# A change to a kernel

A Trainium2 kernel in raw Bass. Each change is traced through the code before it is run; then its result is given, and at the end why.

## The inputs

The reference program's inputs, by name, type and shape:

~~~text
L0_attn_x: float32 [32, 256, 128]
L0_attn_ln_w: float32 [128]
L0_attn_ln_b: float32 [128]
L0_attn_Wq: float32 [128, 64]
L0_attn_Wk: float32 [128, 64]
L0_attn_Wv: float32 [128, 128]
L0_attn_gk_w1: float32 [128, 16]
L0_attn_gk_w2: float32 [16, 64]
L0_attn_gk_b2: float32 [64]
L0_attn_Wg: float32 [128, 128]
L0_attn_rms_w: float32 [8]
L0_attn_Wo: float32 [128, 128]
L0_attn_W1: float32 [128, 256]
L0_attn_b1: float32 [256]
L0_attn_W2: float32 [256, 128]
L0_attn_b2: float32 [128]
L0_ffn_gate_w: float32 [128, 8]
L0_ffn_gate_b: float32 [8]
L0_ffn_w1: float32 [8, 128, 512]
L0_ffn_b1: float32 [8, 512]
L0_ffn_w2: float32 [8, 512, 128]
L0_ffn_b2: float32 [8, 128]
~~~

## The kernel

This version passes the check below. Parts that the changes do not touch are left out, as marked.

~~~python
from contextlib import ExitStack
import numpy as np
import concourse.bass as bass
from concourse import mybir
ALU = mybir.AluOpType
ACT = mybir.ActivationFunctionType
AX = mybir.AxisListType.X
F32 = mybir.dt.float32
BF16 = mybir.dt.bfloat16
I32 = mybir.dt.int32
U32 = mybir.dt.uint32
P = 128
D = 128
T = 256
B = 32
HEADS, DK, DV = 16, 4, 8
KD = HEADS * DK
LOW = 16
NTOK = B * T
NTILE = NTOK // P
PAIRS = B // 2
W4 = 4 * P
# ... lines 23 to 30 stand in the diff
NOWHERE = 1 << 20
EPS = 1e-5
VL = 4
HALVES = DV // VL
C_ID, C_SEL = 0, P
C_BLK = C_SEL + VL * P
# ... lines 37 to 43 stand in the diff
W_K, W_Q, W_V, W_G, W_Z = 0, KD, 2 * KD, 2 * KD + D, 2 * KD + 2 * D
W_RAW, W_ALL = W_Z, W_Z + KD
B_Z, B_Q, B_K, B_V, B_G = 0, 1, 2, 3, 4
BIASES = B_G + HALVES
PACKED = {"Wk": KD, "Wq": KD, "Wv": D, "Wg": D, "ln_w": 1, "ln_b": 1, "rms_w": HALVES, "gk_b2": 1, "gk_w1": LOW,
          "Wo": HALVES * D}
def constants():
    c = np.zeros((P, C_END), np.float32)
    r = np.arange(P)
    c[:, C_ID:C_ID + P] = np.eye(P)
    for v in range(VL):
        c[:, C_SEL + v * P:C_SEL + (v + 1) * P] = (r[:, None] // DK == r[None] // VL) & (r[None] % VL == v)
# ... lines 56 to 62 stand in the diff
    return c
def token_numbers():
    n, th, b = np.meshgrid(np.arange(PAIRS), np.arange(2), np.arange(2), indexing="ij")
    first = (n * 2 * T + b * T + th * P).reshape(-1)
    return (first[None] + np.arange(P)[:, None]).astype(np.int32)
class Chain:
    def __init__(self, sem, per_item):
        self.sem, self.per, self.n, self.item = sem, per_item, 0, 0
    def start(self, item):
        self.item, self.n = item, 0
    def link(self, ins):
        ins.then_inc(self.sem, 1)
        self.n += 1
        assert self.n <= self.per
    def join(self, eng):
        eng.wait_ge(self.sem, self.item * self.per + self.n)
    def end(self):
        assert self.n == self.per, (self.n, self.per)
def pipeline(eng, items, stages, first, unroll, step, slots=None):
# ... lines 82 to 94 left out
def wait_items(eng, sem, item, back, per=1):
    if isinstance(item, int) and item - back + 1 <= 0:
        return
    eng.wait_ge(sem, (item - (back - 1)) * per)
def need(eng, sem, count):
    if count > 0:
        eng.wait_ge(sem, count)
def hold(eng):
    eng.nop(nofuse=True)
def gla_moe(nc, a, out):
    ctx = ExitStack()
    with ctx:
        def sb(name, shape, dt=F32):
            return ctx.enter_context(nc.sbuf_tensor(name, shape, dt))
        def carve(base, at, shape, dt=F32):
            n = int(np.prod(shape[1:]))
            view = base[:, at:at + n]
            names = "abcd"[:len(shape) - 1]
            view = view if dt == F32 else view.bitcast(dt)
            if len(shape) == 2:
                return view
            return view.rearrange(f"p ({' '.join(names)}) -> p {' '.join(names)}",
                                  **{c: m for c, m in zip(names, shape[1:])})
        def sem(name):
            return ctx.enter_context(nc.semaphore(name))
        bank = [ctx.enter_context(nc.psum_tensor(f"bank{i}", [P, 512], F32)) for i in range(8)]
        regions = nc.dram_tensor("expert_regions", (E * REGION + P, REC), F32, kind="Internal").ap()
        v_dram = nc.dram_tensor("values_by_head", (2, 2, HEADS, DV, T), F32, kind="Internal").ap()
        con = sb("con", [P, C_END])
        ident = con[:, C_ID:C_ID + P]
# ... lines 125 to 131 stand in the diff
        field = {n: packed[:, at:at + w] for (n, w), at in zip(PACKED.items(), starts)}
        gk1 = field["gk_w1"]
# ... lines 134 to 136 left out
        wl1, w1 = sb("wl1", [P, FF]), sb("w1", [P, FF])
        bias = sb("bias", [P, BIASES])
# ... lines 139 to 142 left out
        w1_raw, w2 = sb("w1_raw", [P, FF]), sb("w2", [P, 2, D])
        b1_raw, b1 = sb("b1_raw", [P, 2]), sb("b1", [P, 2])
        b2 = sb("b2", [P, D])
        eps, one = sb("eps", [P, 1]), sb("one", [P, 1])
        gate_w, gate_b = sb("gate_w", [P, E]), sb("gate_b", [P, E])
        upper, ones = sb("upper", [P, P], BF16), sb("ones", [P, P], BF16)
# ... lines 149 to 151 left out
        x_sb = sb("x_sb", [P, NTILE * D])
        h2t = sb("h2t", [P, NTOK])
        st, mv1, rs1, lv1 = sb("st", [P, 4, 6]), sb("mv1", [P, 2, 4, 2]), sb("rs1", [P, 2, 4]), sb("lv1", [P, 4])
        st2, mv2, rs2, lv2 = sb("st2", [P, 4, 6]), sb("mv2", [P, 2, 4, 2]), sb("rs2", [P, 2, 4]), sb("lv2", [P, 4])
        row_buffers = sb("row_buffers", [P, 10 * W4])
# ... lines 157 to 161 left out
        kv, states = sb("kv", [P, 2, DV * T]), sb("states", [P, 2, DV * T])
# ... lines 163 to 165 left out
        w_ld, late_ld, e_ld = sem("weights_loaded"), sem("late_weights_loaded"), sem("experts_loaded")
# ... lines 167 to 171 left out
        t1_done, ht_done = sem("x_transposed"), sem("ht_ready")
        v_done, zq_done, k_done, g_done = (sem(n) for n in ("v_done", "zq_done", "k_done", "g_done"))
        v_sb, v_out = sem("v_evacuated"), sem("v_written")
        v_in = [sem(f"v_replicated{q}") for q in range(2)]
        z_abs_ready, z_exped, z_logged, z_sum, decay_ready = (
            sem(n) for n in ("z_abs_ready", "z_exped", "z_logged", "z_sum", "decay_ready"))
        q_sb, sig_exped, sig_logged, sig_ready, gate_ready = (
            sem(n) for n in ("q_evacuated", "sig_exped", "sig_logged", "sig_ready", "gate_ready"))
        kv_ready, scanned, q_applied = sem("kv_ready"), sem("scanned"), sem("q_applied")
        o_half, o_done, o_squared, o_summed, o_logged, o_rstd = (
            sem(n) for n in ("o_half", "o_done", "o_squared", "o_summed", "o_logged", "o_rstd"))
        o_scaled, o_normed, y_done = sem("o_scaled"), sem("o_normed"), sem("y_done")
        xp_ready, ln2_stats, ln2_var, ln2_log, ln2_rstd, ln2_norm = (
            sem(n) for n in ("xp_ready", "ln2_stats", "ln2_var", "ln2_log", "ln2_rstd", "ln2_norm"))
        t2_done, h2t_done, x_summed = sem("t2_done"), sem("h2t_done"), sem("x_summed")
# ... lines 187 to 199 left out
        late_loads = [(numbers[:, :], a["numbers"]),
                      (w2[:, :, :], a["W2"].rearrange("(m p) d -> p m d", p=P)),
                      (b2[:, :], a["b2"].unsqueeze(0).to_broadcast([P, D])), (gate_w[:, :], a["ffn_gate_w"]),
                      (gate_b[:, :], a["ffn_gate_b"].unsqueeze(0).to_broadcast([P, E]))]
        expert_loads = [(ew1[:, :].rearrange("p (e n) -> p e n", e=E), a["ffn_w1"].rearrange("e d n -> d e n")),
                        (ew2[:, :].rearrange("p (e c d) -> p (e c) d", e=E, c=HC),
# ... lines 206 to 469 stand in the diff
        tab_big = scratch[:, 0:E * NTILE]
        tab_ge = scratch[:, 512:512 + SLOTS * E]
        tab_mul = scratch[:, 1100:1100 + SLOTS * E]
        slot_e, slot_row, slot_start = (sb(n, [P, SLOTS]) for n in ("slot_e", "slot_row", "slot_start"))
        slot_ei, slot_rowi = sb("slot_ei", [P, SLOTS], I32), sb("slot_rowi", [P, SLOTS], I32)
        pad_i = sb("pad_i", [P, E], I32)
        pads_ready, table_ready, padded = sem("pads_ready"), sem("table_ready"), sem("padded")
        dve_tab = Chain(sem("dve_table_chain"), 13)
        at = [0]
# ... lines 479 to 497 left out
        def experts_of(eng):
            known = {}
            def get(k, slot, back):
                key = k - back if isinstance(k, int) else ("body", (slot - FIRST_C) % UNROLL_C - back)
                if key not in known:
                    known[key] = eng.value_load(slot_ei[0:1, bass.ds(k - back, 1)], min_val=0, max_val=E - 1)
                return known[key]
# ... lines 505 to 508 left out
        def stored_before(eng, q, turn):
            if not (isinstance(turn, int) and turn <= 0):
                eng.wait_ge(out_sc[q], turn * 16)
        def phase_c_loads(sp):
            sp.wait_ge(pads_ready, 1)
            sp.wait_ge(pad_ready, 1)
            for e in range(E):
# ... lines 516 to 523 stand in the diff
                if live(0):
                    wait_items(sp, xw_done, k, SLOTS_C)
                    wait_items(sp, xb_done, k, SLOTS_C)
                    row = sp.value_load(slot_rowi[0:1, bass.ds(k, 1)], min_val=0, max_val=E * REGION)
                    sp.dma_start(rc[:, slot % SLOTS_C, :], regions[bass.ds(row, P), :]).then_inc(rc_ld[slot % SLOTS_C], 16)
            pipeline(sp, SLOTS, STAGES_C, FIRST_C, UNROLL_C, step, SLOTS_C)
            for q in range(SLOTS_C):
                sp.wait_ge(out_sc[q], 16 * len(range(q, SLOTS, SLOTS_C)))
        def phase_c_pe(pe):
# ... lines 533 to 535 left out
            def step(k, slot, live, turn):
# ... lines 537 to 568 left out
            def step(k, slot, live, turn):
                if live(5):
                    item, s = k - 5, (slot - 5) % 2
                    act.wait_ge(htt_done, item + 1)
                    wait_items(act, y2_done, item, 2)
                    act.activation(c_ht[:, s, :], bank[4 + s][:, :], ACT.Relu).then_inc(relu_done, 1)
                if live(1):
                    item, s, q = k - 1, (slot - 1) % 2, (slot - 1) % SLOTS_C
                    act.wait_ge(rc_ld[q], turn(1) * 16 + 16)
                    wait_items(act, xwt_done, item, 2)
                    act.activation(c_xw[:, s, :], rc[:, q, 0:D], ACT.Copy, scale=rc[:, q, D:D + 1]).then_inc(xw_done, 1)
                if live(7):
                    item, s = k - 7, (slot - 7) % 4
                    act.wait_ge(c_stats, item + 1)
                    act_c.start(item)
                    act_c.link(act.activation(c_lv[:, s:s + 1], c_mv[:, s, 1:2], ACT.Ln, bias=eps[:, :]))
                    act_c.join(act)
                    act.activation(c_rs[:, s:s + 1], c_lv[:, s:s + 1], ACT.Exp, scale=-0.5).then_inc(c_rstd, 1)
                    act_c.end()
                if live(2):
                    item, s = k - 2, (slot - 2) % 2
                    act.wait_ge(xwt_done, item + 1)
                    wait_items(act, h_done, item, 2)
                    act.activation(c_xwt[:, s, :], bank[s][:, 0:P], ACT.Copy).then_inc(xwt_evac, 1)
# ... lines 593 to 596 left out
            def then(ins):
                c.link(ins)
                c.join(dve)
# ... lines 600 to 656 left out
            def step(k, slot, live, turn):
                if live(1):
                    item, q = k - 1, (slot - 1) % SLOTS_C
                    e = expert(k, slot, 1)
                    pool.wait_ge(rc_ld[q], turn(1) * 16 + 16)
                    wait_items(pool, c_stats, item, SLOTS_C)
                    stored_before(pool, q, turn(1))
                    hold(pool)
                    pool.tensor_copy(c_id[:, q:q + 1], rc[:, q, D + 1:REC].bitcast(I32))
                    pool.tensor_tensor(xb[:, q, :], rc[:, q, 0:D], eb2[:, bass.ds(e * D, D)], ALU.add).then_inc(xb_done, 1)
                if live(7):
                    item, q = k - 7, (slot - 7) % SLOTS_C
                    pool.wait_ge(yn_ready, item + 1)
                    hold(pool)
                    pool.indirect_dma_start(
                        out=out, out_offset=bass.IndirectOffsetOnAxis(ap=c_id[:, q:q + 1].bitcast(U32), axis=0),
                        in_=c_y[:, q, :], in_offset=None, bounds_check=NTOK - 1, oob_is_err=False).then_inc(out_sc[q], 16)
# ... lines 674 to 712 left out
        def _(pe):
# ... lines 714 to 796 left out
            for k in range(PAIRS + STAGES_A - 1):
# ... lines 798 to 814 left out
                    project_v(k)
                if on(3):
# ... lines 817 to 823 stand in the diff
            act.preload_act_table_set("natural_log_exp_and_others")
            act.wait_ge(eps_ready, 2)
            act.wait_ge(w_ld, 16 * len(weight_loads))
            act.wait_ge(setup_dve, 3)
            def rstd_first(i):
                act.wait_ge(ln1_var, i + 1)
                act.activation(lv1[:, :], mv1[:, i % 2, :, 1], ACT.Ln, bias=eps[:, :]).then_inc(ln1_log, 1)
                act.wait_ge(ln1_log, i + 1)
                need(act, ln1_norm, i - 1)
                act.activation(rs1[:, i % 2, :], lv1[:, :], ACT.Exp, scale=-0.5).then_inc(ln1_rstd, 1)
            def rstd_second(i):
                act.wait_ge(ln2_var, i + 1)
                act.activation(lv2[:, :], mv2[:, i % 2, :, 1], ACT.Ln, bias=eps[:, :]).then_inc(ln2_log, 1)
                act.wait_ge(ln2_log, i + 1)
                need(act, ln2_norm, i - 1)
                act.activation(rs2[:, i % 2, :], lv2[:, :], ACT.Exp, scale=-0.5).then_inc(ln2_rstd, 1)
# ... lines 840 to 897 left out
            for k in range(PAIRS + STAGES_A - 1):
# ... lines 899 to 925 left out
                    evacuate_q(k - 1)
                if on(1):
# ... lines 928 to 934 stand in the diff
            dve.memset(eps[:, :], EPS).then_inc(eps_ready, 1)
            dve.memset(one[:, :], 1.0).then_inc(eps_ready, 1)
            dve.memset(pad_record[:, 0:D + 1], 0.0)
            dve.memset(pad_record[:, D + 1:REC].bitcast(I32), NOWHERE).then_inc(pad_ready, 1)
# ... lines 939 to 950 left out
            for b in range(2):
                rows = slice(b * KD, (b + 1) * KD)
# ... lines 953 to 1013 left out
            def gate_of(i):
# ... lines 1015 to 1017 left out
                for w in range(HALVES):
                    ins = dve.scalar_tensor_tensor(gate[:, s, w * T:(w + 1) * T], bank[3][:, w * T:(w + 1) * T],
# ... lines 1020 to 1031 left out
            for k in range(PAIRS + STAGES_A - 1):
# ... lines 1033 to 1048 left out
                if on(2):
                    gate_of(k - 2)
                if on(4):
# ... lines 1052 to 1058 stand in the diff
            def norm_first(i):
                pool.wait_ge(ln1_rstd, i + 1)
                need(pool, t1_done, i - 1)
                pool.tensor_tensor(four(xn[:, i % 2, :]), four(x_sb[:, i * W4:(i + 1) * W4]), per_tile(rs1[:, i % 2, :]),
                                   ALU.mult).then_inc(ln1_norm, 1)
            def norm_second(i):
                pool.wait_ge(ln2_rstd, i + 1)
                need(pool, t2_done, i)
                pool.tensor_tensor(four(xn2[:, :]), four(xp[:, i % 2, :]), per_tile(rs2[:, i % 2, :]),
                                   ALU.mult).then_inc(ln2_norm, 1)
            def apply_q(i, w):
                s = i % 2
                if w == 0:
                    pool.wait_ge(scanned, i + 1)
                    pool.wait_ge(q_sb, i + 1)
# ... lines 1074 to 1076 left out
            def scale_of_heads(i):
# ... lines 1078 to 1080 left out
                pool.tensor_tensor(halves(o_scale[:, :]), halves(gate[:, i % 2, :]),
                                   o_rs[:, :].unsqueeze(1).to_broadcast([P, HALVES, T]), ALU.mult).then_inc(o_scaled, 1)
            def sum_x(i):
                pool.wait_ge(xp_ready, i + 1)
                xs = x_sb[:, i * W4:(i + 1) * W4]
                pool.tensor_tensor(xs, xs, xp[:, i % 2, :], ALU.add).then_inc(x_summed, 1)
            for k in range(PAIRS + STAGES_A - 1):
# ... lines 1088 to 1095 left out
                if on(5):
                    sum_x(k - 5)
                if on(0):
# ... lines 1099 to 1105 stand in the diff
    import concourse.bacc as _bacc
    from concourse import mybir as _mybir
    from concourse.bass_utils import run_bass_kernel_spmd as _run
    arrays = {"con": constants(), "numbers": token_numbers()}
    for name, value in inputs.items():
        v = _np.ascontiguousarray(value)
        key = name.replace("L0_attn_", "").replace("L0_ffn_", "ffn_")
        if key == "x":
            v = v.reshape(NTOK, D)
        elif key in ("ln_w", "ln_b"):
# ... lines 1116 to 1135 left out
~~~

## The check

Each version is built for the chip and then run in the instruction-level simulator with its race detector on. The run must end, and the outputs must be finite and agree with the reference within bounds. A version can fail by a data race, a semaphore race, a deadlock, NaN or inf, wrong values, a read of memory that it has not written, or a refusal by the build. The simulator fills memory that was never written with NaN and refuses most reads of bytes that still belong to an earlier tile. The race detector takes semaphore waits and drains, with what follows from them, as order. Queue order serves between TensorE's matmuls and transposes, except in the row-tile case below; on another engine it does not order a compute instruction's write after an earlier compute instruction's read, whatever the distance. It also counts as data races, when nothing orders them, two engines on one PSUM bank and 32-partition quadrant, reads included; two matmuls from different row tiles of one tiling mode into one bank and quadrant; and two Pool instructions in which different Q7 cores both read or both write the same 16 partitions, the cores being counted from each operand's start partition. A wait on an engine's compute instruction covers its earlier compute instructions. Most reads of SBUF or PSUM bytes last written under another tensor's name are refused, padding included.

## Change 1, to the kernel above

~~~diff
--- before.py
+++ after.py
@@ -23,8 +23,7 @@
 E, H = 8, 512
 HC = H // P
 FF = 2 * D
-GT = 8
-GROUPS = NTILE // GT
+BT = 16
 REC = D + 2
 REGION = NTOK + P
 SLOTS = NTILE + E - 1
@@ -37,7 +36,7 @@
 C_CEN = C_BLK + P
 C_UP = C_CEN + P
 C_REV = C_UP + P
-C_J = C_REV + GT * E
+C_J = C_REV + BT * E
 C_BASE = C_J + SLOTS
 C_128 = C_BASE + E
 C_END = C_128 + NTILE
@@ -56,7 +55,7 @@
     c[:, C_BLK:C_BLK + P] = r[:, None] // VL == r[None] // VL
     c[:, C_CEN:C_CEN + P] = np.eye(P) - 1.0 / D
     c[:, C_UP:C_UP + P] = r[:, None] < r[None]
-    c[:, C_REV:C_REV + GT * E] = np.tile(E - np.arange(E), GT)[None]
+    c[:, C_REV:C_REV + BT * E] = np.tile(E - np.arange(E), BT)[None]
     c[:, C_J:C_J + SLOTS] = np.arange(SLOTS)[None]
     c[:, C_BASE:C_BASE + E] = REGION * np.arange(E)[None]
     c[:, C_128:C_128 + NTILE] = P * np.arange(NTILE)[None]
@@ -125,7 +124,7 @@
         sel_v = con[:, C_SEL:C_SEL + VL * P].rearrange("p (v c) -> p v c", v=VL)
         blk = con[:, C_BLK:C_BLK + P]
         centre = con[:, C_CEN:C_CEN + P]
-        rev = con[:, C_REV:C_REV + GT * E].rearrange("p (g e) -> p g e", e=E)
+        rev = con[:, C_REV:C_REV + BT * E].rearrange("p (g e) -> p g e", e=E)
         numbers = sb("numbers", [P, NTILE], I32)
         packed = sb("packed", [P, sum(PACKED.values())])
         starts = np.cumsum([0] + list(PACKED.values())).tolist()
@@ -206,264 +205,289 @@
                          a["ffn_w2"].rearrange("e (c p) d -> p (e c) d", p=P)),
                         (eb1[:, :], a["ffn_b1"].rearrange("e n -> (e n)").unsqueeze(0).to_broadcast([P, E * H])),
                         (eb2[:, :], a["ffn_b2"].rearrange("e n -> (e n)").unsqueeze(0).to_broadcast([P, E * D]))]
-        STAGES_B = 4
-        def stage_b(step):
-            for k in range(GROUPS + STAGES_B - 1):
-                step(k, k % 2, lambda s: 0 <= k - s < GROUPS, None)
-        GW = GT * P
-        u_t = kv[:, :, :].rearrange("p a b -> p (a b)")[:, 0:4 * 512].rearrange("p (h m n) -> p h m n", h=2, m=2)
-        rows = states[:, :, :].rearrange("p a b -> p (a b)")[:, 0:2 * GW].rearrange("p (s n) -> p s n", s=2)
-        x1t = states[:, :, :].rearrange("p a b -> p (a b)")[:, 2 * GW:3 * GW]
-        rec = carve(row_buffers, 0, [P, 4, GT, REC])
-        st3, mv3, lv3, rs3 = sb("st3", [P, GT, 6]), sb("mv3", [P, 2, GT, 2]), sb("lv3", [P, GT]), sb("rs3", [P, GT])
-        shift3 = sb("shift3", [P, GT])
-        logit, score, key, first_hot, tmp = (sb(n, [P, GT, E]) for n in ("logit", "score", "key", "first_hot", "tmp"))
-        picked = sb("picked", [P, 2, GT, E], BF16)
-        top, total, inv, top1, top2, rev1, rev2, gone, row_f = (
-            sb(n, [P, GT]) for n in ("top", "total", "inv", "top1", "top2", "rev1", "rev2", "gone", "row_f"))
-        row_i = sb("row_i", [P, 2, GT], I32)
+        BATCHES = ((0, 4), (4, 8), (8, 12), (12, 14), (14, 16))
+        ENDS = {hi - 1: q for q, (lo, hi) in enumerate(BATCHES)}
+        LOGITS, CHOICE, ROWS = 2, 3, 4
+        STEPS_B = PAIRS + ROWS
+        def tiles(q):
+            return 4 * (BATCHES[q][1] - BATCHES[q][0])
+        def tiles_before(q, of=None):
+            return sum(tiles(j) for j in range(q) if of is None or j % 2 == of)
+        def batch_at(k, behind):
+            return ENDS.get(k - behind)
+        u_t = kv[:, 0, :].rearrange("p (s m n) -> p s m n", s=2, m=2)
+        over_states = states[:, :, :].rearrange("p a b -> p (a b)")
+        x1t = carve(over_states, 0, [P, 2, W4])
+        rec = carve(row_buffers, 0, [P, 2, BT, REC])
+        rec_i = rec[:, :, :, :].bitcast(I32)
+        logit, score, key, first_hot, tmp = (carve(over_states, 2 * W4 + i * BT * E, [P, BT, E]) for i in range(5))
+        st3, mv3 = sb("st3", [P, 4, 6]), sb("mv3", [P, 2, BT, 2])
+        lv3, rs3, shift3 = sb("lv3", [P, BT]), sb("rs3", [P, 2, BT]), sb("shift3", [P, 2, BT])
+        picked = sb("picked", [P, len(BATCHES), BT + 1, E], BF16)
+        top, total, inv, rev1, rev2, top2, gone, weight, row_f = (
+            sb(n, [P, BT]) for n in ("top", "total", "inv", "rev1", "rev2", "top2", "gone", "weight", "row_f"))
+        row_i = sb("row_i", [P, 2, BT], I32)
         next_row = sb("next_row", [P, E])
+        gate_c = sb("gate_c", [P, E])
         b_added, w1_done, gelu_done, w2_done, r_done = (sem(n) for n in ("b_added", "w1_done", "gelu_done", "w2_done", "r_done"))
-        ln3_stats, ln3_rstd, ln3_norm = sem("ln3_stats"), sem("ln3_rstd"), sem("ln3_norm")
-        t3_done, x1t_evac, logits_done = sem("t3_done"), sem("x1t_evac"), sem("logits_done")
+        ln3_stats, ln3_var, ln3_log, ln3_rstd, ln3_shift, ln3_norm = (
+            sem(n) for n in ("ln3_stats", "ln3_var", "ln3_log", "ln3_rstd", "ln3_shift", "ln3_norm"))
+        t3_done, x1t_evac, logits_done, logits_read = (
+            sem(n) for n in ("t3_done", "x1t_evac", "logits_done", "logits_read"))
+        gate_product, gate_centred = sem("gate_product"), sem("gate_centred")
         shifted, exped, picked_ready, prefix_done, rows_ready = (
             sem(n) for n in ("shifted", "exped", "picked_ready", "prefix_done", "rows_ready"))
-        scattered = [sem(f"scattered{q}") for q in range(4)]
-        ln3_shift = sem("ln3_shift")
-        dve_ln3, act_ln3 = Chain(sem("dve_ln3_chain"), 1), Chain(sem("act_ln3_chain"), 1)
-        dve_shift = Chain(sem("dve_shift_chain"), 2)
-        dve_pick = Chain(sem("dve_pick_chain"), 18)
+        scattered = [sem(f"scattered{q}") for q in range(2)]
+        dve_logit, dve_pick = Chain(sem("dve_logit_chain"), 2), Chain(sem("dve_pick_chain"), 17)
+        weighed = sem("weighed")
         dve_row = Chain(sem("dve_row_chain"), 3)
-        rec_i = rec[:, :, :, :].bitcast(I32)
-        def over_experts(ap):
-            return ap.unsqueeze(2).to_broadcast([P, GT, E])
+        def over_experts(ap, n):
+            return ap.unsqueeze(2).to_broadcast([P, n, E])
         def phase_b_pe(pe):
-            def step(k, slot, live, turn):
-                if k == 0:
-                    pe.wait_ge(late_ld, 16 * len(late_loads))
-                    for read in (v_sb, kv_ready, z_sum, q_sb, gate_ready, o_normed, xp_ready, h2t_done, o_logged, scanned):
-                        pe.wait_ge(read, PAIRS)
-                if live(0):
-                    item = k
-                    for hh in range(2):
-                        if item > 0 and hh == 0:
-                            pe.wait_ge(gelu_done, item * 4)
-                        if item > 2 and hh == 1:
-                            pe.wait_ge(x1t_evac, item - 2)
-                        for m in range(2):
-                            pe.matmul(bank[4 * hh + m][:, :], w1[:, m * P:(m + 1) * P],
-                                      h2t[:, bass.ds(item * GW + hh * 512, 512)],
-                                      start=True, stop=True).then_inc(w1_done, 1)
-                if live(0):
-                    item = k
-                    for hh in range(2):
-                        pe.wait_ge(gelu_done, item * 4 + (2 * hh + 2))
-                        if not (isinstance(item, int) and item == 0):
-                            pe.wait_ge(r_done, item * 2 + (hh - 1))
-                        for g in range(4):
-                            for m in range(2):
-                                ins = pe.matmul(bank[2 + hh][:, g * P:(g + 1) * P],
-                                                u_t[:, hh, m, g * P:(g + 1) * P], w2[:, m, :],
-                                                start=(m == 0), stop=(m == 1))
-                        ins.then_inc(w2_done, 1)
-                if live(2):
-                    item = k - 2
-                    pe.wait_ge(ln3_norm, item + 1)
-                    wait_items(pe, x1t_evac, item, 1)
-                    if live(0):
-                        pe.wait_ge(gelu_done, k * 4 + 4)
-                    for g in range(GT):
-                        ins = pe.transpose(bank[4 + g // 4][:, (g % 4) * P:(g % 4 + 1) * P], rec[:, item % 4, g, 0:D], ident)
-                    ins.then_inc(t3_done, 1)
-                def prefix():
-                    if live(3):
-                        item, s = k - 3, (slot - 3) % 2
-                        pe.wait_ge(picked_ready, item + 1)
-                        wait_items(pe, rows_ready, item, 1)
-                        hot = picked[:, s, :, :].rearrange("p g e -> p (g e)")
-                        pe.matmul(bank[7][:, 0:GT * E], upper[:, :], hot, start=True, stop=False)
-                        for d in range(1, GT):
-                            pe.matmul(bank[7][:, d * E:GT * E], ones[:, :], hot[:, 0:(GT - d) * E], start=False,
-                                      stop=(d == GT - 1))
-                        for g in range(GT):
-                            ins = pe.matmul(bank[7][:, GT * E:GT * E + E], ones[:, :], hot[:, g * E:(g + 1) * E],
-                                            start=(g == 0), stop=(g == GT - 1))
-                        ins.then_inc(prefix_done, 1)
-                def logits():
-                    if live(2):
-                        item = k - 2
-                        pe.wait_ge(x1t_evac, item + 1)
-                        wait_items(pe, shifted, item, 1)
-                        for g in range(GT):
-                            ins = pe.matmul(bank[6][:, g * E:(g + 1) * E], x1t[:, g * P:(g + 1) * P], gate_w[:, :],
-                                            start=True, stop=True)
-                        ins.then_inc(logits_done, 1)
-                for part in (prefix, logits) if live(0) else (logits, prefix):
-                    part()
-            return step
+            pe.wait_ge(late_ld, 16 * len(late_loads))
+            for read in (v_sb, kv_ready, z_sum, q_sb, gate_ready, o_normed, xp_ready, h2t_done, o_logged, scanned):
+                pe.wait_ge(read, PAIRS)
+            pe.matmul(bank[7][:, 0:E], centre, gate_w[:, :], start=True, stop=True).then_inc(gate_product, 1)
+            def first_product(i):
+                need(pe, gelu_done, 2 * (i - 1))
+                for m in range(2):
+                    pe.matmul(bank[2 * (i % 2) + m][:, :], w1[:, m * P:(m + 1) * P], h2t[:, i * W4:(i + 1) * W4],
+                              start=True, stop=True).then_inc(w1_done, 1)
+            def transpose_rows(i):
+                pe.wait_ge(r_done, i + 1)
+                need(pe, x1t_evac, i)
+                for g in range(4):
+                    at = i * W4 + g * P
+                    ins = pe.transpose(bank[5][:, g * P:(g + 1) * P], x_sb[:, at:at + P], ident)
+                ins.then_inc(t3_done, 1)
+            def second_product(i):
+                pe.wait_ge(gelu_done, 2 * (i + 1))
+                need(pe, r_done, i)
+                for g in range(4):
+                    for m in range(2):
+                        ins = pe.matmul(bank[4][:, g * P:(g + 1) * P], u_t[:, i % 2, m, g * P:(g + 1) * P], w2[:, m, :],
+                                        start=(m == 0), stop=(m == 1))
+                ins.then_inc(w2_done, 1)
+            def logits(i):
+                q = next(j for j, (lo, hi) in enumerate(BATCHES) if lo <= i < hi)
+                pe.wait_ge(x1t_evac, i + 1)
+                if i == 0:
+                    pe.wait_ge(gate_centred, 1)
+                need(pe, logits_read, q)
+                for g in range(4):
+                    at = (4 * (i - BATCHES[q][0]) + g) * E
+                    ins = pe.matmul(bank[6][:, at:at + E], x1t[:, i % 2, g * P:(g + 1) * P], gate_c[:, :],
+                                    start=True, stop=True)
+                ins.then_inc(logits_done, 1)
+            def prefix(q):
+                n = tiles(q)
+                pe.wait_ge(picked_ready, q + 1)
+                need(pe, rows_ready, q)
+                hot = picked[:, q, :, :].rearrange("p g e -> p (g e)")
+                pe.matmul(bank[7][:, 0:(n + 1) * E], upper[:, :], hot[:, 0:(n + 1) * E], start=True, stop=False)
+                for d in range(1, n + 1):
+                    ins = pe.matmul(bank[7][:, d * E:(n + 1) * E], ones[:, :], hot[:, 0:(n + 1 - d) * E], start=False,
+                                    stop=(d == n))
+                ins.then_inc(prefix_done, 1)
+            for k in range(STEPS_B):
+                if k < PAIRS:
+                    first_product(k)
+                if 0 <= k - 2 < PAIRS:
+                    transpose_rows(k - 2)
+                if 0 <= k - 1 < PAIRS:
+                    second_product(k - 1)
+                if 0 <= k - 2 < PAIRS:
+                    logits(k - 2)
+                q = batch_at(k, ROWS)
+                if q is not None:
+                    prefix(q)
         def phase_b_act(act):
-            def step(k, slot, live, turn):
-                if k == 0:
-                    act.wait_ge(late_ld, 16 * len(late_loads))
-                    act.wait_ge(scanned, PAIRS)
-                if k == 1:
+            act.wait_ge(late_ld, 16 * len(late_loads))
+            act.wait_ge(scanned, PAIRS)
+            def gelu(i):
+                need(act, w2_done, i - 1)
+                for m in range(2):
+                    act.wait_ge(w1_done, 2 * i + m + 1)
+                    act.activation(u_t[:, i % 2, m, :], bank[2 * (i % 2) + m][:, :], ACT.Gelu,
+                                   bias=b1[:, m:m + 1]).then_inc(gelu_done, 1)
+            def evacuate(i):
+                act.wait_ge(t3_done, i + 1)
+                need(act, logits_done, i - 1)
+                act.activation(x1t[:, i % 2, :], bank[5][:, :], ACT.Copy).then_inc(x1t_evac, 1)
+            def rstd(q):
+                n = tiles(q)
+                act.wait_ge(ln3_var, BATCHES[q][1])
+                need(act, logits_read, q - 1)
+                act.activation(lv3[:, 0:n], mv3[:, q % 2, 0:n, 1], ACT.Ln, bias=eps[:, :]).then_inc(ln3_log, 1)
+                act.wait_ge(ln3_log, q + 1)
+                act.activation(rs3[:, q % 2, 0:n], lv3[:, 0:n], ACT.Exp, scale=-0.5).then_inc(ln3_rstd, 1)
+            def norm_rows(q, part):
+                first = 4 * BATCHES[q][0]
+                act.wait_ge(ln3_shift, q + 1)
+                if q == 0 and part == 0:
                     for read in (t1_done, o_scaled, y_done, x_summed, ln2_norm):
                         act.wait_ge(read, PAIRS)
                     act.wait_ge(v_out, 16 * PAIRS)
-                if 1 < k <= GROUPS:
+                need(act, scattered[q % 2], 16 * tiles_before(q, q % 2))
+                for g in range(4 * part, 4 * part + 4):
+                    at = (first + g) * P
+                    ins = act.activation(rec[:, q % 2, g, 0:D], x_sb[:, at:at + P], ACT.Identity,
+                                         bias=shift3[:, q % 2, g:g + 1], scale=rs3[:, q % 2, g:g + 1])
+                ins.then_inc(ln3_norm, 1)
+            def exps(q):
+                n = tiles(q)
+                act.wait_ge(shifted, q + 1)
+                need(act, weighed, q)
+                act.activation(score[:, 0:n, :], logit[:, 0:n, :], ACT.Exp).then_inc(exped, 1)
+            for k in range(STEPS_B):
+                if k < PAIRS:
+                    gelu(k)
+                if 0 <= k - 2 < PAIRS:
+                    evacuate(k - 2)
+                q = batch_at(k, LOGITS)
+                if q is not None:
                     act.preload_act_table_set("natural_log_exp_and_others")
-                if live(1):
-                    item, s = k - 1, (slot - 1) % 2
-                    act.wait_ge(ln3_stats, item + 1)
-                    act_ln3.start(item)
-                    act_ln3.link(act.activation(lv3[:, :], mv3[:, s, :, 1], ACT.Ln, bias=eps[:, :]))
-                    act_ln3.join(act)
-                    act.activation(rs3[:, :], lv3[:, :], ACT.Exp, scale=-0.5).then_inc(ln3_rstd, 1)
-                    act_ln3.end()
-                if live(3):
-                    act.wait_ge(shifted, (k - 3) + 1)
-                    act.activation(score[:, :, :], logit[:, :, :], ACT.Exp).then_inc(exped, 1)
-                if live(0):
-                    item = k
-                    for hh in range(2):
-                        for m in range(2):
-                            act.wait_ge(w1_done, item * 4 + (2 * hh + m + 1))
-                            if item > 0:
-                                act.wait_ge(w2_done, item * 2 + (hh - 1))
-                            act.activation(u_t[:, hh, m, :], bank[4 * hh + m][:, :], ACT.Gelu,
-                                           bias=b1[:, m:m + 1]).then_inc(gelu_done, 1)
-                    if k == 0:
-                        act.preload_act_table_set("natural_log_exp_and_others")
-                def normed_rows():
-                    if live(1):
-                        item, s, q = k - 1, (slot - 1) % 2, (k - 1) % 4
-                        act.wait_ge(ln3_shift, item + 1)
-                        if item >= 4:
-                            act.wait_ge(scattered[q], 16 * GT * (item // 4))
-                        for g in range(GT):
-                            ins = act.activation(rec[:, q, g, 0:D], rows[:, s, g * P:(g + 1) * P], ACT.Identity,
-                                                 bias=shift3[:, g:g + 1], scale=rs3[:, g:g + 1])
-                        ins.then_inc(ln3_norm, 1)
-                def transposed_rows():
-                    if live(2):
-                        item = k - 2
-                        act.wait_ge(t3_done, item + 1)
-                        wait_items(act, logits_done, item, 1)
-                        act.activation(x1t[:, 0:512], bank[4][:, :], ACT.Copy)
-                        act.activation(x1t[:, 512:1024], bank[5][:, :], ACT.Copy).then_inc(x1t_evac, 1)
-                for part in (normed_rows, transposed_rows) if live(0) else (transposed_rows, normed_rows):
-                    part()
-            return step
+                    rstd(q)
+                    norm_rows(q, 0)
+                    exps(q)
+                    if k + 1 < PAIRS:
+                        act.preload_act_table_set("gelu_and_others")
+                for behind in range(1, 4):
+                    q = batch_at(k, LOGITS + behind)
+                    if q is not None and 4 * behind < tiles(q):
+                        norm_rows(q, behind)
         def phase_b_dve(dve):
-            def step(k, slot, live, turn):
-                if k == 0:
-                    dve.wait_ge(late_ld, 16 * len(late_loads))
-                    dve.wait_ge(o_done, PAIRS)
-                    dve.tensor_copy(next_row[:, :], con[:, C_BASE:C_BASE + E])
-                if live(3):
-                    item = k - 3
-                    dve_shift.start(item)
-                    dve.wait_ge(logits_done, item + 1)
-                    dve_shift.link(dve.tensor_tensor(logit[:, :, :], bank[6][:, 0:GT * E].rearrange("p (g e) -> p g e", e=E),
-                                                     gate_b[:, :].unsqueeze(1).to_broadcast([P, GT, E]), ALU.add))
-                    dve_shift.join(dve)
-                    dve_shift.link(dve.tensor_reduce(top[:, :], logit[:, :, :], AX, ALU.max))
-                    dve_shift.join(dve)
-                    dve.tensor_tensor(logit[:, :, :], logit[:, :, :], over_experts(top[:, :]),
-                                      ALU.subtract).then_inc(shifted, 1)
-                    dve_shift.end()
-                if live(1):
-                    item, s = k - 1, (slot - 1) % 2
-                    dve.wait_ge(ln3_rstd, item + 1)
-                    dve.scalar_tensor_tensor(shift3[:, :], mv3[:, s, :, 0], -1.0, rs3[:, :], ALU.mult,
-                                             ALU.mult).then_inc(ln3_shift, 1)
-                if live(3):
-                    item, s = k - 3, (slot - 3) % 2
-                    c = dve_pick
-                    c.start(item)
-                    def then(ins):
-                        c.link(ins)
-                        c.join(dve)
-                    dve.wait_ge(exped, item + 1)
-                    then(dve.tensor_reduce(total[:, :], score[:, :, :], AX, ALU.add))
-                    then(dve.reciprocal(inv[:, :], total[:, :]))
-                    then(dve.tensor_tensor(score[:, :, :], score[:, :, :], over_experts(inv[:, :]), ALU.mult))
-                    then(dve.tensor_reduce(top1[:, :], score[:, :, :], AX, ALU.max))
-                    then(dve.tensor_tensor(key[:, :, :], score[:, :, :], over_experts(top1[:, :]), ALU.is_equal))
-                    then(dve.tensor_tensor(key[:, :, :], key[:, :, :], rev, ALU.mult))
-                    then(dve.tensor_reduce(rev1[:, :], key[:, :, :], AX, ALU.max))
-                    then(dve.tensor_tensor(first_hot[:, :, :], rev, over_experts(rev1[:, :]), ALU.is_equal))
-                    then(dve.scalar_tensor_tensor(tmp[:, :, :], first_hot[:, :, :], -2.0, score[:, :, :], ALU.mult, ALU.add))
-                    then(dve.tensor_reduce(top2[:, :], tmp[:, :, :], AX, ALU.max))
-                    then(dve.tensor_tensor(key[:, :, :], tmp[:, :, :], over_experts(top2[:, :]), ALU.is_equal))
-                    then(dve.tensor_tensor(key[:, :, :], key[:, :, :], rev, ALU.mult))
-                    then(dve.tensor_reduce(rev2[:, :], key[:, :, :], AX, ALU.max))
-                    then(dve.tensor_scalar(gone[:, :], top2[:, :], 0.0, float(E), ALU.is_le, ALU.mult))
-                    then(dve.tensor_tensor(rev2[:, :], rev2[:, :], gone[:, :], ALU.add))
-                    then(dve.tensor_tensor(rev1[:, :], rev1[:, :], rev2[:, :], ALU.min))
-                    dve.tensor_tensor(picked[:, s, :, :], rev, over_experts(rev1[:, :]), ALU.is_equal).then_inc(picked_ready, 1)
-                    dve.wait_ge(picked_ready, item + 1)
-                    then(dve.tensor_tensor(tmp[:, :, :], score[:, :, :], picked[:, s, :, :], ALU.mult))
-                    then(dve.tensor_reduce(rec[:, item % 4, :, D], tmp[:, :, :], AX, ALU.add))
-                    hold(dve)
-                    dve.tensor_copy(rec_i[:, item % 4, :, D + 1], numbers[:, bass.ds(item * GT, GT)])
-                    c.end()
-                if live(0):
-                    item, s = k, slot % 2
-                    dve.wait_ge(b_added, item + 1)
-                    wait_items(dve, ln3_norm, item, 2)
-                    for hh in range(2):
-                        dve.wait_ge(w2_done, item * 2 + (hh + 1))
-                        dve.tensor_tensor(rows[:, s, hh * 512:(hh + 1) * 512], bank[2 + hh][:, :],
-                                          x_sb[:, bass.ds(item * GW + hh * 512, 512)], ALU.add).then_inc(r_done, 1)
-                        dve.wait_ge(r_done, item * 2 + hh + 1)
-                        for g in range(4 * hh, 4 * hh + 4):
-                            ins = dve.bn_stats(st3[:, g, :], rows[:, s, g * P:(g + 1) * P])
-                    dve_ln3.start(item)
-                    dve_ln3.link(ins)
-                    dve_ln3.join(dve)
-                    hold(dve)
-                    for g in range(GT):
-                        ins = dve.bn_aggr(mv3[:, s, g, :], st3[:, g, :])
-                    ins.then_inc(ln3_stats, 1)
-                    dve_ln3.end()
-                if live(3):
-                    item, s = k - 3, (slot - 3) % 2
-                    if item >= 2:
-                        dve.wait_ge(scattered[(item - 2) % 4], 16 * GT * ((item - 2) // 4 + 1))
-                    dve_row.start(item)
-                    dve.wait_ge(prefix_done, item + 1)
-                    dve_row.link(dve.tensor_tensor(tmp[:, :, :], bank[7][:, 0:GT * E].rearrange("p (g e) -> p g e", e=E),
-                                                   next_row[:, :].unsqueeze(1).to_broadcast([P, GT, E]), ALU.add))
-                    dve_row.join(dve)
-                    dve_row.link(dve.tensor_tensor(tmp[:, :, :], tmp[:, :, :], picked[:, s, :, :], ALU.mult))
-                    dve_row.join(dve)
-                    dve.tensor_tensor(next_row[:, :], next_row[:, :], bank[7][:, GT * E:GT * E + E], ALU.add)
-                    dve_row.link(dve.tensor_reduce(row_f[:, :], tmp[:, :, :], AX, ALU.add))
-                    dve_row.join(dve)
-                    dve.tensor_copy(row_i[:, s, :], row_f[:, :]).then_inc(rows_ready, 1)
-                    dve_row.end()
-            return step
+            dve.wait_ge(late_ld, 16 * len(late_loads))
+            for read in (o_done, t1_done, o_scaled, y_done, x_summed, ln2_norm):
+                dve.wait_ge(read, PAIRS)
+            dve.wait_ge(v_out, 16 * PAIRS)
+            dve.memset(picked[:, :, :, :], 0.0)
+            dve.tensor_copy(next_row[:, :], con[:, C_BASE:C_BASE + E])
+            dve.wait_ge(gate_product, 1)
+            dve.tensor_copy(gate_c[:, :], bank[7][:, 0:E]).then_inc(gate_centred, 1)
+            def rows_of(i):
+                dve.wait_ge(b_added, i // 2 + 1)
+                dve.wait_ge(w2_done, i + 1)
+                at = i * W4
+                dve.tensor_tensor(x_sb[:, at:at + W4], bank[4][:, :], x_sb[:, at:at + W4], ALU.add).then_inc(r_done, 1)
+                dve.wait_ge(r_done, i + 1)
+                need(dve, ln3_var, i)
+                for g in range(4):
+                    ins = dve.bn_stats(st3[:, g, :], x_sb[:, at + g * P:at + (g + 1) * P])
+                ins.then_inc(ln3_stats, 1)
+            def var_of(i):
+                q = next(j for j, (lo, hi) in enumerate(BATCHES) if lo <= i < hi)
+                dve.wait_ge(ln3_stats, i + 1)
+                need(dve, ln3_rstd, q - 1)
+                need(dve, ln3_shift, q - 1)
+                for g in range(4):
+                    ins = dve.bn_aggr(mv3[:, q % 2, 4 * (i - BATCHES[q][0]) + g, :], st3[:, g, :])
+                ins.then_inc(ln3_var, 1)
+            def logits_of(q):
+                n, c = tiles(q), dve_logit
+                c.start(q)
+                dve.wait_ge(ln3_rstd, q + 1)
+                if q >= 2:
+                    dve.wait_ge(ln3_norm, BATCHES[q - 2][1])
+                dve.scalar_tensor_tensor(shift3[:, q % 2, 0:n], mv3[:, q % 2, 0:n, 0], -1.0, rs3[:, q % 2, 0:n], ALU.mult,
+                                         ALU.mult).then_inc(ln3_shift, 1)
+                dve.wait_ge(logits_done, BATCHES[q][1])
+                need(dve, exped, q)
+                dve.tensor_tensor(logit[:, 0:n, :], bank[6][:, 0:n * E].rearrange("p (g e) -> p g e", e=E),
+                                  over_experts(rs3[:, q % 2, 0:n], n), ALU.mult).then_inc(logits_read, 1)
+                dve.wait_ge(logits_read, q + 1)
+                c.link(dve.tensor_tensor(logit[:, 0:n, :], logit[:, 0:n, :],
+                                         gate_b[:, :].unsqueeze(1).to_broadcast([P, n, E]), ALU.add))
+                c.join(dve)
+                c.link(dve.tensor_reduce(top[:, 0:n], logit[:, 0:n, :], AX, ALU.max))
+                c.join(dve)
+                dve.tensor_tensor(logit[:, 0:n, :], logit[:, 0:n, :], over_experts(top[:, 0:n], n),
+                                  ALU.subtract).then_inc(shifted, 1)
+                c.end()
+            def second_of(q):
+                n, c = tiles(q), dve_pick
+                c.start(q)
+                def then(ins):
+                    c.link(ins)
+                    c.join(dve)
+                r = rev[:, 0:n, :]
+                dve.wait_ge(exped, q + 1)
+                then(dve.scalar_tensor_tensor(key[:, 0:n, :], score[:, 0:n, :], 1.0, r, ALU.is_ge, ALU.mult))
+                then(dve.tensor_reduce(rev1[:, 0:n], key[:, 0:n, :], AX, ALU.max))
+                then(dve.tensor_tensor(first_hot[:, 0:n, :], r, over_experts(rev1[:, 0:n], n), ALU.is_equal))
+                then(dve.scalar_tensor_tensor(tmp[:, 0:n, :], first_hot[:, 0:n, :], -2.0, score[:, 0:n, :], ALU.mult, ALU.add))
+                then(dve.tensor_reduce(top2[:, 0:n], tmp[:, 0:n, :], AX, ALU.max))
+                then(dve.tensor_tensor(key[:, 0:n, :], tmp[:, 0:n, :], over_experts(top2[:, 0:n], n), ALU.is_equal))
+                then(dve.tensor_tensor(key[:, 0:n, :], key[:, 0:n, :], r, ALU.mult))
+                then(dve.tensor_reduce(rev2[:, 0:n], key[:, 0:n, :], AX, ALU.max))
+                then(dve.tensor_reduce(total[:, 0:n], score[:, 0:n, :], AX, ALU.add))
+                then(dve.reciprocal(inv[:, 0:n], total[:, 0:n]))
+                then(dve.tensor_tensor(top2[:, 0:n], top2[:, 0:n], inv[:, 0:n], ALU.mult))
+            def choice_of(q):
+                n, c = tiles(q), dve_pick
+                def then(ins):
+                    c.link(ins)
+                    c.join(dve)
+                r = rev[:, 0:n, :]
+                then(dve.tensor_scalar(gone[:, 0:n], top2[:, 0:n], 0.0, float(E), ALU.is_le, ALU.mult))
+                then(dve.tensor_tensor(rev2[:, 0:n], rev2[:, 0:n], gone[:, 0:n], ALU.add))
+                then(dve.tensor_tensor(rev1[:, 0:n], rev1[:, 0:n], rev2[:, 0:n], ALU.min))
+                dve.tensor_tensor(picked[:, q, 0:n, :], r, over_experts(rev1[:, 0:n], n),
+                                  ALU.is_equal).then_inc(picked_ready, 1)
+                dve.wait_ge(picked_ready, q + 1)
+                then(dve.tensor_tensor(tmp[:, 0:n, :], score[:, 0:n, :], picked[:, q, 0:n, :], ALU.mult))
+                then(dve.tensor_reduce(weight[:, 0:n], tmp[:, 0:n, :], AX, ALU.add))
+                need(dve, scattered[q % 2], 16 * tiles_before(q, q % 2))
+                then(dve.tensor_tensor(rec[:, q % 2, 0:n, D], weight[:, 0:n], inv[:, 0:n], ALU.mult))
+                hold(dve)
+                at = 4 * BATCHES[q][0]
+                dve.tensor_copy(rec_i[:, q % 2, 0:n, D + 1], numbers[:, at:at + n]).then_inc(weighed, 1)
+                c.end()
+            def places_of(q):
+                n, c = tiles(q), dve_row
+                c.start(q)
+                dve.wait_ge(prefix_done, q + 1)
+                dve.wait_ge(weighed, q + 1)
+                c.link(dve.tensor_tensor(tmp[:, 0:n, :], bank[7][:, 0:n * E].rearrange("p (g e) -> p g e", e=E),
+                                         next_row[:, :].unsqueeze(1).to_broadcast([P, n, E]), ALU.add))
+                c.join(dve)
+                c.link(dve.tensor_tensor(tmp[:, 0:n, :], tmp[:, 0:n, :], picked[:, q, 0:n, :], ALU.mult))
+                c.join(dve)
+                dve.tensor_tensor(next_row[:, :], next_row[:, :], bank[7][:, n * E:(n + 1) * E], ALU.add)
+                c.link(dve.tensor_reduce(row_f[:, 0:n], tmp[:, 0:n, :], AX, ALU.add))
+                c.join(dve)
+                dve.tensor_copy(row_i[:, q % 2, 0:n], row_f[:, 0:n]).then_inc(rows_ready, 1)
+                c.end()
+            for k in range(STEPS_B):
+                q = batch_at(k, CHOICE)
+                if q is not None:
+                    second_of(q)
+                if 0 <= k - 1 < PAIRS:
+                    rows_of(k - 1)
+                    var_of(k - 1)
+                if q is not None:
+                    choice_of(q)
+                q = batch_at(k, LOGITS)
+                if q is not None:
+                    logits_of(q)
+                q = batch_at(k, ROWS)
+                if q is not None:
+                    places_of(q)
         def phase_b_pool(pool):
-            def add_b2(item):
-                pool.wait_ge(x_summed, 2 * item + 2)
-                xs = x_sb[:, item * GW:(item + 1) * GW].rearrange("p (g d) -> p g d", d=D)
-                pool.tensor_tensor(xs, xs, b2[:, :].unsqueeze(1).to_broadcast([P, GT, D]), ALU.add).then_inc(b_added, 1)
-            def step(k, slot, live, turn):
-                if k == 0:
-                    pool.wait_ge(late_ld, 16 * len(late_loads))
-                    add_b2(0)
-                if live(-1):
-                    add_b2(k + 1)
-                if live(3):
-                    item, q = k - 3, (k - 3) % 4
-                    pool.wait_ge(rows_ready, item + 1)
-                    for g in range(GT):
-                        pool.indirect_dma_start(
-                            out=regions,
-                            out_offset=bass.IndirectOffsetOnAxis(ap=row_i[:, item % 2, g:g + 1].bitcast(U32), axis=0),
-                            in_=rec[:, q, g, :], in_offset=None).then_inc(scattered[q], 16)
-            return step
+            pool.wait_ge(late_ld, 16 * len(late_loads))
+            for i in range(PAIRS // 2):
+                pool.wait_ge(x_summed, 2 * i + 2)
+                xs = x_sb[:, 2 * i * W4:2 * (i + 1) * W4].rearrange("p (g d) -> p g d", d=D)
+                pool.tensor_tensor(xs, xs, b2[:, :].unsqueeze(1).to_broadcast([P, 8, D]), ALU.add).then_inc(b_added, 1)
+            for q in range(len(BATCHES)):
+                pool.wait_ge(rows_ready, q + 1)
+                pool.wait_ge(weighed, q + 1)
+                pool.wait_ge(ln3_norm, BATCHES[q][1])
+                for g in range(tiles(q)):
+                    pool.indirect_dma_start(
+                        out=regions,
+                        out_offset=bass.IndirectOffsetOnAxis(ap=row_i[:, q % 2, g:g + 1].bitcast(U32), axis=0),
+                        in_=rec[:, q % 2, g, :], in_offset=None).then_inc(scattered[q % 2], 16)
         STAGES_C, FIRST_C, UNROLL_C, SLOTS_C = 8, 23, 16, 8
         tab_cnt, tab_n, tab_end = (sb(n, [P, E]) for n in ("tab_cnt", "tab_n", "tab_end"))
         scratch = kv[:, :, :].rearrange("p a b -> p (a b)")
@@ -516,8 +540,8 @@
                 row = sp.value_load(pad_i[0:1, e:e + 1], min_val=0, max_val=E * REGION)
                 sp.dma_start(regions[bass.ds(row, P), :], pad_record[:, :]).then_inc(padded, 16)
             sp.wait_ge(table_ready, 1)
-            for q in range(4):
-                sp.wait_ge(scattered[q], 16 * GT * (GROUPS // 4))
+            for q in range(2):
+                sp.wait_ge(scattered[q], 16 * tiles_before(len(BATCHES), q))
             sp.wait_ge(padded, 16 * E)
             sp.wait_ge(pad_out, 16)
             def step(k, slot, live, turn):
@@ -817,7 +841,7 @@
                     output_product(k - 3)
                 if on(2):
                     sum_keys(k - 2, 0)
-            stage_b(phase_b_pe(pe))
+            phase_b_pe(pe)
             phase_c_pe(pe)
         @block.scalar
         def _(act):
@@ -928,7 +952,7 @@
                     sig_log_of(k - 1)
                 if on(1):
                     z_log_of(k - 1)
-            stage_b(phase_b_act(act))
+            phase_b_act(act)
             phase_c_act(act)
         @block.vector
         def _(dve):
@@ -1052,7 +1076,7 @@
                     stats_second(k - 4)
                 if on(2):
                     scan(k - 2)
-            stage_b(phase_b_dve(dve))
+            phase_b_dve(dve)
             phase_c_dve(dve)
         @block.gpsimd
         def _(pool):
@@ -1099,7 +1123,7 @@
                     norm_first(k)
                 if on(3):
                     scale_of_heads(k - 3)
-            stage_b(phase_b_pool(pool))
+            phase_b_pool(pool)
             phase_c_pool(pool)
 def kernel(**inputs):
     import numpy as _np
~~~

### Trace

**Step 1. The hunks in order.**
- Constants: `GT`/`GROUPS` go, `BT = 16` comes, and `C_REV` is 128 columns wide.
- `rev` view: `BT * E`.
- Phase B body: five batches of pairs. `u_t` lies on `kv[:, 0, :]`; `x1t` and five [P,16,8] tables lie on `states`. `rec` is [P,2,16,REC] on `row_buffers`. Banks 0-3 hold the first product, 4 the second, 5 transposes, 6 logits, 7 prefix. New semaphores include `ln3_var`, `logits_read`, `weighed` and two `scattered`.
- Phase C loads: two `scattered` waits.
- Four call sites: `stage_b(...)` becomes direct calls.

**Step 2. Sizes.** `states` holds 4096 floats per partition. `x1t` takes 1024 and the tables 5*128 = 640, ending at 1664. `rec` takes 2*16*130 = 4160 of 5120. `u_t` takes 2*2*512 = 2048, exactly `kv[:, 0, :]`. Bank 7 uses at most 17*8 = 136 columns. Everything fits.

**Step 3. Batch schedule.** `ENDS` = {3:0, 7:1, 11:2, 13:3, 15:4}, with tiles 16, 16, 16, 8, 8. LOGITS steps are k = 5, 9, 13, 15, 17. CHOICE steps are 6, 10, 14, 16, 18. ROWS steps are 7, 11, 15, 17, 19. `STEPS_B` = 20 covers all of them.

**Step 4. Does the pair pipeline deadlock?** At k=5 PE does `first_product(5)` after `gelu_done` 8, then `transpose_rows(3)` after `r_done` 4 (DVE step 4), then `second_product(4)`, then `logits(3)` after `x1t_evac` 4. ScalarE runs `evacuate(3)` before `rstd(0)`, so that wait is met. DVE runs `rows_of(4)` on `w2_done` 5, then `logits_of(0)` on `ln3_rstd` 1 and `logits_done` 4. ScalarE `exps(0)` waits `shifted` 1. At k=0 and k=1 the first products need nothing more, and the last step, 19, only runs `prefix(4)` and `places_of(4)`. No cycle appears.

**Step 5. PSUM reuse.** Bank 2*(i%2)+m is rewritten after `gelu_done` 2(i-1), which covers item i-2. Bank 4 is rewritten after `r_done` i, bank 5 after `x1t_evac` i, bank 6 after `logits_read` q and bank 7 after `rows_ready` q. The first use of bank 7, `gate_product`, is read by DVE before `gate_centred`, and `logits(0)` waits for that ahead of `prefix(0)`. No two engines meet in a bank.

**Step 6. First writes and chains.** `picked` is cleared by memset before use, so the extra block n is zero for the counts. `dve_pick` has 11 links in `second_of` and 6 in `choice_of`, which equals 17. `dve_logit` has 2 and `dve_row` has 3. `prefix` puts each tile's predecessors in its own block and the full count in block n. `gate_c` is `centre` times the gate, and the scale `rs3` is applied on the logits, which is algebraically the normalised product. `x1t` over `states` is written only after `t3_done`, whose chain passes `r_done` and so DVE's `o_done` wait. Operands are PSUM reads by DVE and ScalarE only; Pool touches SBUF.

**Step 7. Who fills a `rec` slot, and what does Pool wait for?** ScalarE fills it in parts of four tiles: part 0 at the LOGITS step, and later parts by `for behind in range(1, 4)`: `q = batch_at(k, LOGITS + behind)`. Pool waits `pool.wait_ge(ln3_norm, BATCHES[q][1])`. The count equals the batch's end only if the parts finish in batch order.

Batch 0: parts at k = 5, 6, 7, 8, increments 1 to 4; Pool waits 4. Batch 1: parts at k = 9 to 12, increments 5 to 8; Pool waits 8. Both agree.

Batch 2 starts at k=13 and batch 3 at k=15, only two steps later, while batch 2 has four parts:
- k=13: (2,0), count 9.
- k=14: (2,1), count 10.
- k=15: (3,0) from the LOGITS branch, count 11; then behind=2 gives (2,2), count 12.
- k=16: behind=1 gives `ENDS.get(13)` = 3, so (3,1), count 13; behind=3 gives `ENDS.get(11)` = 2, so (2,3), count 14.

Pool's wait for batch 2 is `ln3_norm` 12. It is met by (2,2), two parts before (2,3), which writes `rec[:, 0, 12:16, 0:D]`.

**Step 8. Could another wait cover (2,3)?** Pool also waits `rows_ready` 3 and `weighed` 3. `weighed` 3 comes from `choice_of(2)` at DVE step 14. `rows_ready` 3 comes from `places_of(2)` at step 15, which waits `prefix_done` 3, issued by PE at step 15. None of these depends on ScalarE's step 16. DVE's step 15 `logits_of(3)` waits `ln3_rstd` 4 and `ln3_norm` 8, both from before. In the other direction, (2,3) waits `scattered[0]` >= 256, which is batch 0's total, so it is not placed after batch 2's reads either. Pool's indirect DMAs with g = 12 to 15 read `rec[:, 0, g, :]` while ScalarE's write of those bytes is unordered with them. On this schedule no semaphore joins the two accesses.

**Step 9. Other users of that count.** `logits_of(4)` waits `ln3_norm` 12 before overwriting the first 8 columns of `shift3[:, 0]`, of which (2,3) reads 12 to 15. It also waits `ln3_rstd` 5, from a later ScalarE instruction, and that covers (2,3). `rs3[:, 0]` rewritten in `rstd(4)` follows a wait on `ln3_log` 5, which also covers it. Pool's wait of 14 for batch 3 includes (3,1) at 13, and 16 for batch 4 is the total. Only the batch 2 scatter is left open.

**Step 10. Scatter slots.** `scattered[0]` totals 16*(16+16+8) = 640 and `scattered[1]` 16*(16+8) = 384, as phase C waits. `choice_of(2)` waits 256 before batch 2 can be issued, so two batches do not share a semaphore in flight. `row_i` reuse is covered by the same wait.

**Step 11. Weighing.** The build should accept the sizes and operands, and no wait is unreachable. The missing order in steps 7 and 8 exists on every schedule, because it follows from the issue order of the parts. Wrong rows in the regions could follow from it, but the race detector should meet the unordered DMA read and ScalarE write of `rec` first. The comparison `score >= 1.0` relies on exp(0) being exactly 1, a lesser doubt about values. The forecast is a data race.

Verdict before the run: it fails with a data race (chance of passing: 4 in 100).

### Result

The version failed with a data race.

~~~text
RaceCondition: Single-core race (core 0)
READ(row_buffers) without proper synchronization with prior op WRITE(row_buffers) which is Activation instruction #416, but this READ is only synchronized with Activation instructions through #410. The current op is SDMA packets on SWDGE queue 0 (qPoolDynamic) engines 0,1,2,3,4,5,6,7,8,9,10,11,12,13,14,15 (#44 on engine 0).
Prior Instruction I-5693 : ACT Activation wait:S[scattered0]>=256 out=[dt.float32@row_buffers_set+1560:[[5120, 128], [1, 128]]] in=[dt.float32@x_sb_set+5632:[[8192, 128], [1, 128]], dt.float32@shift3_set+12:[[32, 128], [1, 1]], dt.float32@rs3_set+12:[[32, 128], [1, 1]], 0] func=ActivationFunctionType.Identity 
Current Instruction I-9421 :  PL DMACopy out=[dt.float32@expert_regions_set:[[130, 66688], [1, 130]]] in=[dt.float32@row_buffers_set+1560:[[5120, 128], [1, 130]], dt.uint32@row_i_set+12:[[32, 128], [1, 1]], R[Pool_last_index_9419]] queue=qPoolDynamic mode=Copy oob_is_err=True cce_op=AluOpType.bypass single_packet=False ant_dge_precooked=False  update:S[scattered0]+=16
~~~

## Trying a fix

Steps 7 and 8 found it: `row_buffers` offset 1560 is 12*130, and `x_sb` 5632 is tile 44, so the Activation is part (2,3), left out by the Pool wait for 12. One `ln3_norm` per slot parity keeps increments in batch order; the `shift3` wait of step 9 needs it too.

~~~diff
--- before.py
+++ after.py
@@ -231,6 +231,7 @@
         gate_c = sb("gate_c", [P, E])
         b_added, w1_done, gelu_done, w2_done, r_done = (sem(n) for n in ("b_added", "w1_done", "gelu_done", "w2_done", "r_done"))
-        ln3_stats, ln3_var, ln3_log, ln3_rstd, ln3_shift, ln3_norm = (
-            sem(n) for n in ("ln3_stats", "ln3_var", "ln3_log", "ln3_rstd", "ln3_shift", "ln3_norm"))
+        ln3_stats, ln3_var, ln3_log, ln3_rstd, ln3_shift = (
+            sem(n) for n in ("ln3_stats", "ln3_var", "ln3_log", "ln3_rstd", "ln3_shift"))
+        ln3_norm = [sem(f"ln3_norm{q}") for q in range(2)]
         t3_done, x1t_evac, logits_done, logits_read = (
             sem(n) for n in ("t3_done", "x1t_evac", "logits_done", "logits_read"))
@@ -334,5 +335,5 @@
                     ins = act.activation(rec[:, q % 2, g, 0:D], x_sb[:, at:at + P], ACT.Identity,
                                          bias=shift3[:, q % 2, g:g + 1], scale=rs3[:, q % 2, g:g + 1])
-                ins.then_inc(ln3_norm, 1)
+                ins.then_inc(ln3_norm[q % 2], 1)
             def exps(q):
                 n = tiles(q)
@@ -389,5 +390,5 @@
                 dve.wait_ge(ln3_rstd, q + 1)
                 if q >= 2:
-                    dve.wait_ge(ln3_norm, BATCHES[q - 2][1])
+                    dve.wait_ge(ln3_norm[q % 2], tiles_before(q, q % 2) // 4)
                 dve.scalar_tensor_tensor(shift3[:, q % 2, 0:n], mv3[:, q % 2, 0:n, 0], -1.0, rs3[:, q % 2, 0:n], ALU.mult,
                                          ALU.mult).then_inc(ln3_shift, 1)
@@ -483,5 +484,5 @@
                 pool.wait_ge(rows_ready, q + 1)
                 pool.wait_ge(weighed, q + 1)
-                pool.wait_ge(ln3_norm, BATCHES[q][1])
+                pool.wait_ge(ln3_norm[q % 2], tiles_before(q + 1, q % 2) // 4)
                 for g in range(tiles(q)):
                     pool.indirect_dma_start(
~~~

Pool now waits for 4, 4, 8, 6 and 10 on the batch's own semaphore. Within a parity the parts run in batch order: (2,3) at k=16 precedes (4,0) at k=17. Part (2,3) needs only batch 0's scatters, so no cycle arises. One more semaphore is needed, and left-out lines are unlikely to use `ln3_norm`. The main risk is a fault in batches 3 and 4 or phase C that the race hid, or wrong values. Chance of passing: 83 in 100.

The patched version passed the check.

The run confirms that per-parity counts close the race and, for the simulator, that batches 3 and 4, phase C and the values pass; the patched version was not run on a chip. It cures the fault with one more semaphore, and holds batch 2's scatters back until part (2,3) is done, which is the order that was missing. That no left-out line uses `ln3_norm` cannot be read from the printed code; the try assumed it, and only the passing run supports it. "Part (2,3) needs only batch 0's scatters" omits `act.wait_ge(ln3_shift, q + 1)`. "The `shift3` wait of step 9 needs it too" overstates: `ln3_rstd` 5 already covered it.

## Why change 1 failed

The rule is from the code and message: of its producer's own work, a count covers only what was issued up to it, whichever batch that belongs to. In the starting kernel, PE waited for `ln3_norm` before transposing `rec`, which led through the logits to `rows_ready`. The change transposes `x_sb`, so that path is gone. The Trainium skill's big-picture page calls unsynced concurrent access a real hazard, so a chip could scatter batch 0's old rows.

The trace in hindsight. The forecast was right. Step 7 decided it by counting each part in ScalarE's issue order, and step 8 closed the other paths through `weighed`, `rows_ready` and `scattered[0]`. The patched version leaves `score[:, 0:n, :], 1.0` as it was and meets the value check in the simulator, so step 11's doubt about exp(0) being exactly 1 is settled there but not for a chip. The shared-counter wait that step 9 found covered by `ln3_rstd` was not what the message reported.

To carry over. When work split into parts shares one semaphore and batches vary in length, list the increments in the producer's issue order and check that each consumer's count lands no earlier than the last part it needs, or that another wait covers that part. When a transpose is moved to another source buffer, check which readers relied on its wait for the old one.
